# A change to a kernel

A Trainium2 kernel in raw Bass. Each change is traced through the code before it is run; then its result is given, and at the end why.

## The inputs

From the reference program:

~~~python
kernel_name = 'mk_flamingo_gated_d1_seqx_r8_a998d9'
~~~

The reference program's inputs, by name, type and shape:

~~~text
x: float32 [4, 256, 256]
ctx_1024: float32 [4, 256, 128]
g_xattn: float32 [1]
g_ffn: float32 [1]
L0_xattn_in_proj_w: float32 [256, 128]
L0_xattn_conv_w: float32 [256, 4]
L0_xattn_conv_b: float32 [256]
L0_xattn_x_proj_w: float32 [40, 256]
L0_xattn_dt_proj_w: float32 [256, 8]
L0_xattn_dt_proj_b: float32 [256]
L0_xattn_A_log: float32 [256, 16]
L0_xattn_D: float32 [256]
L0_ffn_gate_w: float32 [256, 8]
L0_ffn_w0: float32 [8, 256, 512]
L0_ffn_w1: float32 [8, 256, 512]
L0_ffn_wo: float32 [8, 512, 256]
L0_ffn_decoder_segment_ids: int32 [4, 256]
L0_ffn_decoder_positions: int32 [4, 256]
~~~

## The kernel

This version passes the check below. Parts that the changes do not touch are left out, as marked.

~~~python
from contextlib import ExitStack
import numpy as np
import concourse.bass as bass
from concourse import mybir
F32 = mybir.dt.float32
F32R = mybir.dt.float32r
I32 = mybir.dt.int32
U32 = mybir.dt.uint32
ALU = mybir.AluOpType
ACT = mybir.ActivationFunctionType
AX_X = mybir.AxisListType.X
P = 128
B, L, DX = 4, 256, 256
DM, DI, DS, DC, DR = 128, 256, 16, 4, 8
E, MH, TOPK = 8, 512, 2
TOK = B * L
NBLK = TOK // P
NQ = 2
QB = B // NQ
QT = QB * L
QBLK = QT // P
NT = NQ * DS * 2
SLOTS = (TOK * TOPK - E) // P + E
EPS = 1e-5
GATE_AT = (34, 35)
TURN_X_AT, X_OUT_AT, BASE_AT, BASE_OUT_AT = (10, 23), (16, 29), (17, 30), (23, 35)
TURN_GZ_AT, ROUTER_AT, RANKS_AT = 34, 40, 46
RESIDUAL_AT = (37, 38)
VARIANCE_AT = 39
RSTD_AT = 41
BEST_AT = 43
PLACE_AT = 49
ROOT_AT = 41
NORM_AT = (43, 45)
UNROLL = 6
WARM = (2, 3, 1)
SPLITS = tuple((w, e, k) for w, experts in ((1, range(6)), (0, range(E)), (1, range(6, E))) for e in experts for k in range(2))
SPLIT_AT = (4, 7, 10, 13, 16, 20, 24, 28, 32) + tuple(range(34, 64, 2))
POOL_SPLITS = 28
COLS = SLOTS + SLOTS % 2
BC_HI, BC_LO = 32, 64
RING = 4
C_RING = 4
def build(nc, x, ctx_1024, g_xattn, g_ffn, in_proj_w, conv_w, conv_b, x_proj_w, dt_proj_w, dt_proj_b,
          A_log, D, gate_w, w0, w1, wo, out):
    stack = ExitStack()
    with stack:
        def sb(name, shape, dt=F32):
            return stack.enter_context(nc.sbuf_tensor(name, shape, dt))
        def sem(name):
            return stack.enter_context(nc.semaphore(name))
# ... lines 52 to 54 left out
        WO = sb("WO", [P, E, 4, DX])
# ... lines 56 to 58 left out
        def early_part(n):
            taken[0] += n
            return early[:, taken[0] - n:taken[0]]
        ctx_sb = early_part(NBLK * DM).rearrange("p (t d) -> p t d", t=NBLK)
        ctxT = early_part(B * (L + DC - 1)).rearrange("p (b l) -> p b l", b=B)
        tapw = early_part(2 * DC * DM).rearrange("p (h k d) -> p h k d", h=2, k=DC)
# ... lines 65 to 74 left out
        BC = sb("BC", [P, NQ, QT], F32R)
# ... lines 76 to 78 left out
        delta_sb, du_sb = (in_WO(n).rearrange("p e k n -> p (e k n)").rearrange("p (q h t) -> p q h t", q=NQ, h=2) for n in (0, 1))
        zs = in_WO(2).rearrange("p e k n -> p (e k n)").rearrange("p (t d) -> p t d", t=NBLK)
        C_rep = in_WO(3).rearrange("p e k n -> p (e k n)").rearrange("p (r t) -> p r t", r=C_RING)
        sel = sb("sel", [P, 2 * DS], F32R)
        at_dA = nc.sbuf_base
        dA = sb("dA", [P, 2, QT])
# ... lines 85 to 89 left out
        u = sb("u", [P, NQ, 2, QT])
        xn = u[:, :, :, :].rearrange("p q h t -> p (q h t)").rearrange("p (t d) -> p t d", t=NBLK)
        xs = sb("xs", [P, NBLK, DX])
        ident = sb("ident", [P, P])
        ones = sb("ones", [P, P])
        before = sb("before", [P, P])
        Aneg = sb("Aneg", [P, 2, DS])
        xprojT = sb("xprojT", [P, 2, BC_LO + 2 * DS])
        dtw_sb = sb("dtw_sb", [P, 2, DR])
        dtwT = sb("dtwT", [DR, 2, P])
        convw = sb("convw", [P, 2, DC])
        cols = sb("cols", [P, 3, 2])
        scratch = sb("scratch", [1, 1])
        vec_rows = sb("vec_rows", [6, P])
        gates = sb("gates", [P, 2])
        tg = sb("tg", [P, 2])
        stats = sb("stats", [P, 2, NBLK, 6])
        mv = sb("mv", [P, 2, NBLK, 2])
        vare = sb("vare", [P, 2, NBLK])
        std = sb("std", [P, 2, NBLK])
        rstd = sb("rstd", [P, 2, NBLK])
        nmr = sb("nmr", [P, NBLK])
        gate_sb = sb("gate_sb", [P, 2, E])
        lg = sb("lg", [P, QT])
        xproj_sb = lg[0:DR + 2 * DS, 0:DX]
        ended = lg[:, 0:SLOTS * E].rearrange("p (s e) -> p s e", e=E)
        gc, gc_gz = sb("gc", [P, 2, E]), sb("gc_gz", [P, 2, E])
        base = sb("base", [P, NBLK, E])
        logits = sb("logits", [P, NBLK, E])
        top = sb("top", [P, NBLK, 8])
        topi = sb("topi", [P, NBLK, 8], U32)
        topf = sb("topf", [P, NBLK, TOPK])
        iota_e = sb("iota_e", [P, QBLK, E])
        result_id = sb("result_id", [P, NQ, TOPK, QBLK])
# ... lines 124 to 131 left out
        count = sb("count", [P, NQ, E])
        iota_k = sb("iota_k", [P, E, NBLK])
        over = sb("over", [P, E, NBLK])
        tiles = sb("tiles", [P, E])
        tile_end = sb("tile_end", [P, E])
# ... lines 137 to 151 left out
        x_at = sb("x_at", [P, COLS], U32)
        gap = sb("gap", [P, NBLK])
        egap = sb("egap", [P, NBLK])
        eden = sb("eden", [P, NBLK])
        wts = sb("wts", [P, NQ, TOPK, QBLK])
        w_at = sb("w_at", [P, COLS])
        sp_exp = [dA[:, h, :] for h in range(2)] + [tapwT[:, h, :, :].rearrange("p k e -> p (k e)") for h in range(2)]
        delta, du = ([t[:, q, h, :] for q in range(NQ) for h in range(2)] for t in (delta_sb, du_sb))
        hid = dA
        def overlay(name, shape, offset):
            return nc.alloc_sbuf_tensor_at(name, shape, F32R, offset=offset)
        x_tile = [hC[:, 0, i * DX:(i + 1) * DX] for i in range(2)]
        row_hot = overlay("row_hot", [P, NQ * TOPK * QBLK, P], at_states)
        slot_w = overlay("slot_w", [P, 2, NQ * TOPK * QBLK, COLS], at_dA)
        w_hi, w_lo = (overlay(name, [P, NQ * TOPK * QBLK], at_dA + (6 + i) * 512) for i, name in enumerate(("w_hi", "w_lo")))
        slot_id = overlay("slot_id", [P, NQ * TOPK * QBLK, COLS], at_hC + 2 * DX * 4)
        xT_hi_t = overlay("xT_hi", [P, 2, 2, P], at_states + QT * 4)
        xT_lo_t = overlay("xT_lo", [P, 2, 2, P], at_states)
        hidT_hi, hidT_lo = (overlay(n, [P, 4, P], at_states + b * QT * 4) for n, b in (("hidT_hi", 2), ("hidT_lo", 3)))
        WO_hi, WO_lo = (overlay(n, [P, 4, DX], at_u + b * 4 * DX * 4) for n, b in (("WO_hi", 0), ("WO_lo", 1)))
        xT_hi, xT_lo = ([t[:, i, :, :] for i in range(2)] for t in (xT_hi_t, xT_lo_t))
        W0_hi, W1_hi = overlay("W0_hi", [P, E, 2, MH], at_W0_hi), overlay("W1_hi", [P, E, 2, MH], at_W1_hi)
        W0_lo, W1_lo = overlay("W0_lo", [P, E, 2, MH], at_W), overlay("W1_lo", [P, E, 2, MH], at_W + E * 2 * MH * 4)
        y_tile = [lg[:, i * DX:(i + 1) * DX] for i in range(2)]
        dt_lo = xT[0:DR, :, :]
        PD = [stack.enter_context(nc.psum_tensor(f"PD{i}", [P, 512], F32)) for i in range(2)]
        PU = [stack.enter_context(nc.psum_tensor(f"PU{i}", [P, 512], F32)) for i in range(2)]
        PY = stack.enter_context(nc.psum_tensor("PY", [P, 2, QT], F32))
        PZ = [stack.enter_context(nc.psum_tensor(f"PZ{i}", [P, 512], F32)) for i in range(2)]
        bank = [PD[0][:, :], PD[1][:, :], PU[0][:, :], PU[1][:, :], PY[:, 0, :], PY[:, 1, :], PZ[0][:, :], PZ[1][:, :]]
        xprojT_ps = [bank[3][:, h * 64:h * 64 + DR + 2 * DS] for h in range(2)]
        dtwT_ps = [bank[3][0:DR, (h + 1) * P:(h + 2) * P] for h in range(2)]
        cols_ps = bank[3][:, 3 * P:3 * P + 6]
        gate_sum = bank[3][:, 3 * P + 8:3 * P + 8 + E]
        inwT_ps = bank[0][:, 0:2 * P]
        CONV = [bank[i] for i in (0, 1)]
        XI = [bank[i] for i in (2, 4)]
        XD = [bank[i][0:BC_LO + 2 * DS, :] for i in (5, 4)]
        DRAW = [bank[i] for i in (6, 7, 6, 7)]
        DEC, BCR = bank[0:2], bank[2:4]
        LOGITS, RANKS = ((bank[7], bank[7]), (bank[0], bank[1])), (bank[6], bank[2])
        TABLE, WARMED = bank[3], bank[4]
        x_rows = nc.dram_tensor("x_rows", [TOK, DX], F32, kind="Internal").ap()
        ld = {n: sem("ld_" + n) for n in ("ctx", "inw", "convw", "small", "x", "gates", "w", "wo")}
        consts = sem("consts")
        tapw_ok, ctxT_ps, ctxT_ok, tapT_ps, tapT_ok = map(sem, ("tapw_ok", "ctxT_ps", "ctxT_ok", "tapT_ps", "tapT_ok"))
        smallT_ps, small_ok, Aexp_ok, Aneg_ok, sel_ok = map(sem, ("smallT_ps", "small_ok", "Aexp_ok", "Aneg_ok", "sel_ok"))
        tanh_ok, stats_ok, std_ok, rstd_ok, zs_ok = map(sem, ("tanh_ok", "stats_ok", "std_ok", "rstd_ok", "zs_ok"))
        inwT_ps_ok, inwT_ok, xi_ps = map(sem, ("inwT_ps_ok", "inwT_ok", "xi_ps"))
        taps_ok = [sem("taps_ok0"), sem("taps_ok1")]
        conv_ps, u_ok, xd_ps, dt_ok, bc_hi, bc_lo, draw_ps, abs_ok, relu_ok, sp_exp_ok, sp_ln_ok, one_plus, rest_ok, base_ok = map(
            sem, ("conv_ps", "u_ok", "xd_ps", "dt_ok", "bc_hi", "bc_lo", "draw_ps", "abs_ok", "relu_ok", "sp_exp_ok", "sp_ln_ok",
                  "one_plus", "rest_ok", "base_ok"))
        delta_ok, du_ok = sem("delta_ok"), sem("du_ok")
        dec_clear, b_ps, c_ps, c_ok = sem("dec_clear"), sem("b_ps"), sem("c_ps"), sem("c_ok")
        skip_ok, gz_ok, turned_ps = sem("skip_ok"), sem("gz_ok"), sem("turned_ps")
        exp_done, dbu_done, scan_done, hc_done, y_done = map(sem, ("exp_done", "dbu_done", "scan_done", "hc_done", "y_done"))
        row_f_ok = sem("row_f_ok")
        x_stored, row_hot_ok, slot_id_ok, table_ps, y_at_ok, x_at_ok = map(
            sem, ("x_stored", "row_hot_ok", "slot_id_ok", "table_ps", "y_at_ok", "x_at_ok"))
        x2_ok, stats2_ok, std2_ok, rstd2_ok, xn_ok, logit_ps = map(
            sem, ("x2_ok", "stats2_ok", "std2_ok", "rstd2_ok", "xn_ok", "logit_ps"))
        gc_ok, xT_turned, xT_kept, base_ps, base_kept = map(
            sem, ("gc_ok", "xT_turned", "xT_kept", "base_ps", "base_kept"))
        route, mask_ok, rank_ps, rank_out, egap_ok, slots_ok = map(
            sem, ("route", "mask_ok", "rank_ps", "rank_out", "egap_ok", "slots_ok"))
        W_hi_ok, W_lo_pool, W_lo_dve, xT_split = map(sem, ("W_hi_ok", "W_lo_pool", "W_lo_dve", "xT_split"))
        w_hi_ok, w_lo_ok = sem("w_hi_ok"), sem("w_lo_ok")
        gap_ok, cols_ok, table_set = sem("gap_ok"), sem("cols_ok"), sem("table_set")
        x_in = [sem("x_in0"), sem("x_in1")]
        xT_ps, xT_ok, g_ps, u_ps, silu_ok, hid_ok, hidT_ps, hidT_ok, hidT_split, WO_ok, WO_split, y_ps, y_sb = map(
            sem, ("xT_ps", "xT_ok", "g_ps", "u_ps", "silu_ok", "hid_ok", "hidT_ps", "hidT_ok", "hidT_split", "WO_ok", "WO_split",
                  "y_ps", "y_sb"))
        y_out = [sem("y_out0"), sem("y_out1")]
        slot_hot_ok, wts_ok, slot_w_ok, w_at_ps, w_at_ok = map(sem, ("slot_hot_ok", "wts_ok", "slot_w_ok", "w_at_ps", "w_at_ok"))
        stored = sem("stored")
        block = stack.enter_context(nc.Block())
        def whole_part(i):
            w, e, k = SPLITS[i]
            return (W0, W1)[w][:, e, k, :]
        def hi_part(i):
            w, e, k = SPLITS[i]
            return (W0_hi, W1_hi)[w][:, e, k, :]
        def lo_part(i):
            w, e, k = SPLITS[i]
            return (W0_lo, W1_lo)[w][:, e, k, :]
        def rows_hot(eng, q):
            n = TOPK * QBLK
            rf = row_f[:, q, :, :].rearrange("p k t -> p (k t)").rearrange("p (n o) -> p n o", o=1).to_broadcast((P, n, P))
            ri = iota_row[:, :].rearrange("p (o r) -> p o r", o=1).to_broadcast((P, n, P))
            eng.wait_ge(row_f_ok, q + 1)
            eng.tensor_tensor(row_hot[:, q * n:(q + 1) * n, :], ri, rf, ALU.is_equal).then_inc(row_hot_ok, 1)
        def delta_and_du(eng, c):
            eng.wait_ge(sp_ln_ok, c + 1)
            eng.wait_ge(base_ok, c + 1)
            eng.tensor_tensor(delta[c], sp_ln[c], sp_rest[c], ALU.add).then_inc(delta_ok, 1)
            eng.wait_ge(delta_ok, c + 1)
            eng.tensor_tensor(du[c], delta[c], u[:, c // 2, c % 2, :], ALU.mult).then_inc(du_ok, 1)
        @block.sync
        def _(sp):
# ... lines 252 to 260 left out
            def store_rows(q):
                sp.wait_ge(xn_ok, QBLK * (q + 1))
                sp.dma_start(x_rows[q * QT:(q + 1) * QT, :].rearrange("(t p) d -> p t d", p=P),
                             xn[:, q * QBLK:(q + 1) * QBLK, :]).then_inc(x_stored, 16)
                sp.wait_ge(x2_ok, (q + 1) * QB)
                sp.dma_start(out[q * QT:(q + 1) * QT, :].rearrange("(t p) d -> p t d", p=P),
                             xs[:, q * QBLK:(q + 1) * QBLK, :]).then_inc(stored, 16)
            def load_WO(n):
                for e in range(2 * n, 2 * n + 2):
                    sp.dma_start(WO[:, e, :, :], wo[e].rearrange("(k p) n -> p k n", p=P)).then_inc(ld["wo"], 16)
# ... lines 271 to 283 left out
        def _(pool):
# ... lines 285 to 289 left out
            pool.wait_ge(consts, 2)
            pool.tensor_tensor(sel[:, :], ident[:, BC_HI:BC_HI + 2 * DS], ident[:, BC_LO:BC_LO + 2 * DS], ALU.add).then_inc(sel_ok, 1)
            pool.memset(ones[:, :], 1.0).then_inc(consts, 1)
            pool.memset(before[:, :], 1.0).then_inc(consts, 1)
# ... lines 294 to 297 left out
            pool.memset(carry[:, :, 0:1], 0.0).then_inc(consts, 1)
            for tab, pattern in ((iota_e, [[0, QBLK], [1, E]]), (iota_c, [[0, 1], [1, COLS]]), (iota_k, [[0, E], [P, NBLK]]),
                                 (iota_s, [[1, SLOTS], [0, E]])):
                pool.iota(tab[:, :, :], pattern=pattern, base=0, channel_multiplier=0,
# ... lines 302 to 308 left out
            def softplus_base(c):
                pool.wait_ge(relu_ok, c + 1)
                pool.wait_ge(rest_ok, c + 1)
                pool.tensor_tensor(sp_rest[c], sp_relu[c], sp_rest[c], ALU.subtract).then_inc(base_ok, 1)
            def lower(i):
                pool.wait_ge(W_hi_ok, i + 1)
                pool.tensor_tensor(lo_part(i), whole_part(i), hi_part(i), ALU.subtract).then_inc(W_lo_pool, 1)
            def times_C(at, end):
                for n in range(at, end):
                    pair = n // 2
                    pool.wait_ge(c_ok, pair + 1)
                    pool.wait_ge(scan_done, n + 1)
                    if n >= 2:
                        pool.wait_ge(y_done, n - 1)
                    pool.tensor_tensor(hC[:, n % 2, :], states[:, n % RING, :], C_rep[:, pair % C_RING, :], ALU.mult).then_inc(hc_done, 1)
                    if n in SPLIT_AT:
                        lower(SPLIT_AT.index(n))
# ... lines 326 to 336 left out
            def x_gather(s):
                if s >= 2:
                    pool.wait_ge(xT_ps, s - 1)
                pool.indirect_dma_start(out=x_tile[s % 2], out_offset=None, in_=x_rows,
                                        in_offset=bass.IndirectOffsetOnAxis(ap=x_at[:, s:s + 1], axis=0)).then_inc(x_in[s % 2], 16)
            for s in range(4):
                x_gather(s)
            pool.wait_ge(stored, 16 * NQ)
            for s in range(SLOTS):
                if s + 4 < SLOTS:
                    x_gather(s + 4)
                if s:
                    pool.wait_ge(y_out[1 - s % 2], 16 * ((s + 1) // 2))
                pool.wait_ge(y_sb, s + 1)
                pool.indirect_dma_start(out=out, out_offset=bass.IndirectOffsetOnAxis(ap=y_at[:, s:s + 1], axis=0),
                                        in_=y_tile[s % 2], in_offset=None, compute_op=ALU.add).then_inc(y_out[s % 2], 16)
        @block.scalar
        def _(act):
            for v, vec in enumerate((conv_b, dt_proj_b, D)):
                act.dma_start(vec_rows[2 * v:2 * v + 2, :], vec.rearrange("(h p) -> h p", p=P)).then_inc(ld["small"], 16)
            act.dma_start(xproj_sb[:, :], x_proj_w).then_inc(ld["small"], 16)
            act.dma_start(dtw_sb[:, :, :], dt_proj_w.rearrange("(h p) r -> p h r", p=P)).then_inc(ld["small"], 16)
            act.dma_start(Aneg[:, :, :], A_log.rearrange("(h p) n -> p h n", p=P)).then_inc(ld["small"], 16)
            act.dma_start(gate_sb[:, :, :], gate_w.rearrange("(k p) e -> p k e", p=P)).then_inc(ld["small"], 16)
            for i, gv in enumerate((g_xattn, g_ffn)):
                act.dma_start(gates[:, i:i + 1], gv.rearrange("(a n) -> a n", a=1).to_broadcast((P, 1))).then_inc(ld["gates"], 16)
            act.wait_ge(inwT_ps_ok, 1)
            act.activation(inwT, inwT_ps, ACT.Copy).then_inc(inwT_ok, 1)
            for h in range(2):
                act.wait_ge(tapT_ps, h + 1)
                act.activation(tapwT[:, h, :, :].rearrange("p k e -> p (k e)"), bank[6 + h], ACT.Copy).then_inc(tapT_ok, 1)
            act.wait_ge(ld["gates"], 32)
            act.activation(tg[:, :], gates[:, :], ACT.Tanh).then_inc(tanh_ok, 1)
            act.wait_ge(stats_ok, NBLK * 2 + 1)
            act.activation(std[:, 0, :], vare[:, 0, :], ACT.Sqrt).then_inc(std_ok, 1)
            act.wait_ge(cols_ok, 1)
            def normed(blocks):
                act.wait_ge(rstd2_ok, 2 * (blocks[-1] // QBLK + 1))
                for i in blocks:
                    act.activation(xn[:, i, :], xs[:, i, :], ACT.Identity, bias=nmr[:, i:i + 1],
                                   scale=rstd[:, 1, i:i + 1]).then_inc(xn_ok, 1)
            def x_out(q):
                for k in range(2):
                    act.wait_ge(xT_turned, 2 * q + k + 1)
                    if q:
                        act.wait_ge(base_ps, q)
                    act.activation(xT[:, k, :], PZ[k][:, :], ACT.Copy).then_inc(xT_kept, 1)
            def base_out(q):
                act.wait_ge(base_ps, q + 1)
                act.activation(base[:, q * QBLK:(q + 1) * QBLK, :].rearrange("p t e -> p (t e)"), PZ[0][:, 0:QBLK * E], ACT.Copy).then_inc(base_kept, 1)
            def upper(i):
                act.activation(hi_part(i), whole_part(i), ACT.Copy).then_inc(W_hi_ok, 1)
            def silu_u(c):
                q, h = divmod(c, 2)
                if q:
                    act.wait_ge(taps_ok[h], DC)
                else:
                    act.wait_ge(conv_ps, c + 1)
                act.activation(u[:, q, h, :], u[:, q, h, :] if q else CONV[c], ACT.Silu, bias=cols[:, 0, h:h + 1]).then_inc(u_ok, 1)
            def silu_z(i):
                act.activation(zs[:, i, :], xs[:, i, :], ACT.Silu, bias=nmr[:, i:i + 1],
                               scale=rstd[:, 0, i:i + 1]).then_inc(zs_ok, 1)
            act.wait_ge(rstd_ok, 2)
            for i in range(2):
                silu_z(i)
            silu_u(0)
            for i in range(2, 7):
                silu_z(i)
            for c in range(1, 2 * NQ):
                silu_u(c)
            silu_z(7)
            act.preload_act_table_set("natural_log_exp_and_others")
            act.wait_ge(ld["small"], 16 * 7)
            act.activation(Aneg[:, :, :], Aneg[:, :, :], ACT.Exp).then_inc(Aexp_ok, 1)
            def magnitude(c):
                act.wait_ge(relu_ok, c + 1)
                act.activation(sp_exp[c], DRAW[c], ACT.Abs, bias=cols[:, 1, c % 2:c % 2 + 1]).then_inc(abs_ok, 1)
            def exponent(c):
                act.wait_ge(abs_ok, c + 1)
                act.activation(sp_exp[c], sp_exp[c], ACT.Exp, scale=-1.0).then_inc(sp_exp_ok, 1)
            def logarithm(c):
                act.wait_ge(sp_exp_ok, c + 1)
                act.activation(sp_ln[c], sp_exp[c], ACT.Ln, bias=1.0).then_inc(sp_ln_ok, 1)
            def rows_hi(q):
                act.wait_ge(dt_ok, q + 1)
                act.wait_ge(consts, 3)
                act.activation(BC[0:BC_LO + 2 * DS, q, :], XD[q], ACT.Copy).then_inc(bc_hi, 1)
            def decay(at, end):
                for n in range(at, end):
                    q, pair, h = n // (2 * DS), n // 2, n % 2
                    if n in X_OUT_AT:
                        x_out(X_OUT_AT.index(n))
                    if n in BASE_OUT_AT:
                        base_out(BASE_OUT_AT.index(n))
                    if n in SPLIT_AT:
                        if n == SPLIT_AT[0]:
                            act.wait_ge(ld["w"], 16 * 2 * E)
                        if SPLITS[SPLIT_AT.index(n)] == (0, 0, 0):
                            act.wait_ge(delta_ok, 2 * NQ)
                            act.wait_ge(sp_ln_ok, 2 * NQ)
                        upper(SPLIT_AT.index(n))
                    if h == 0:
                        act.wait_ge(c_ps, pair + 1)
                        if pair >= C_RING:
                            act.wait_ge(hc_done, 2 * (pair - C_RING + 1))
                        act.activation(C_rep[:, pair % C_RING, :], BCR[(pair + 1) % 2], ACT.Copy).then_inc(c_ok, 1)
                    act.wait_ge(delta_ok, 2 * q + h + 1)
                    if n >= 2:
                        act.wait_ge(scan_done, n - 1)
                    act.activation(DEC[n % 2].rearrange("p (b l) -> p b l", b=QB)[:, :, 1:L],
                                   delta[2 * q + h].rearrange("p (b l) -> p b l", b=QB)[:, :, 1:L],
                                   ACT.Exp, scale=Aneg[:, h, pair % DS:pair % DS + 1]).then_inc(exp_done, 1)
            def root(q):
                act.wait_ge(stats2_ok, (q + 1) * (2 * QBLK + 1))
                act.activation(std[:, 1, q * QBLK:(q + 1) * QBLK], vare[:, 1, q * QBLK:(q + 1) * QBLK], ACT.Sqrt).then_inc(std2_ok, 1)
            rows_hi(0)
            rows_hi(1)
            magnitude(0)
            magnitude(1)
            exponent(0)
            exponent(1)
            logarithm(0)
            logarithm(1)
            act.wait_ge(Aneg_ok, 1)
            act.wait_ge(dec_clear, 2)
            decay(0, 4)
            magnitude(2)
            decay(4, 5)
            magnitude(3)
            decay(5, 6)
            exponent(2)
            decay(6, 7)
            exponent(3)
            decay(7, 8)
            logarithm(2)
            decay(8, 9)
            logarithm(3)
            decay(9, ROOT_AT)
            root(0)
            act.preload_act_table_set("natural_log_exp_and_others")
            decay(ROOT_AT, NORM_AT[0])
            normed((0, 1))
            decay(NORM_AT[0], NORM_AT[1])
            normed((2, 3))
            decay(NORM_AT[1], NT)
            act.wait_ge(exp_done, NT)
            act.activation(scratch[:, :], std[0:1, 0, 0:1], ACT.Sqrt).then_inc(table_set, 1)
            act.wait_ge(b_ps, NT // 2)
            act.wait_ge(c_ps, NT // 2)
            for i in range(len(SPLIT_AT), len(SPLITS)):
                upper(i)
            root(1)
            normed(range(QBLK, NBLK))
            act.wait_ge(gap_ok, 1)
            act.activation(egap[:, :], gap[:, :], ACT.Exp).then_inc(egap_ok, 1)
            act.wait_ge(table_set, 1)
            act.activation(scratch[:, :], std[0:1, 0, 0:1], ACT.Silu).then_inc(table_set, 1)
            act.wait_ge(ld["wo"], 16 * E)
            act.wait_ge(x_stored, 16 * NQ)
            def xT_out(s, i):
                act.wait_ge(xT_ps, s + 1)
                if not (isinstance(s, int) and s < 2):
                    act.wait_ge(u_ps, s - 1)
                act.activation(xT_hi[i].rearrange("p k t -> p (k t)"), bank[6][:, i * DX:(i + 1) * DX], ACT.Copy).then_inc(xT_ok, 1)
            def silu(s, i):
                act.wait_ge(g_ps, s + 1)
                if not (isinstance(s, int) and s < 2):
                    act.wait_ge(hidT_ps, s - 1)
                act.activation(hid[:, i, :], bank[i][:, :], ACT.Silu).then_inc(silu_ok, 1)
            def hidT_out(s, i):
                act.wait_ge(hidT_ps, s + 1)
                if not (isinstance(s, int) and s < 1):
                    act.wait_ge(y_ps, s)
                act.activation(hidT_hi[:, :, :].rearrange("p k t -> p (k t)"), bank[4 + i], ACT.Copy).then_inc(hidT_ok, 1)
            def WO_out(s):
                expert = act.value_load(slot_tab[0:1, bass.ds(s, 1)], min_val=0, max_val=E - 1)
                if not (isinstance(s, int) and s < 1):
                    act.wait_ge(y_ps, s)
                for h in range(2):
                    cut = slice(2 * h, 2 * h + 2)
                    act.activation(WO_hi[:, cut, :].rearrange("p k n -> p (k n)"),
                                   WO[:, bass.ds(expert, 1), cut, :].rearrange("p o k n -> p (o k n)"), ACT.Copy).then_inc(WO_ok, 1)
            def y_out_of_bank(s, i, reused):
                act.wait_ge(y_ps, s + 1)
                if reused is not None:
                    act.wait_ge(y_out[i], reused)
                act.activation(y_tile[i], bank[7][:, i * DX:(i + 1) * DX], ACT.Copy,
                               scale=w_at[:, bass.ds(s, 1)]).then_inc(y_sb, 1)
            def expert_tile(s, i, reused):
                hidT_out(s, i)
                if not (isinstance(s, int) and s + 2 >= SLOTS):
                    xT_out(s + 2, i)
                if not (isinstance(s, int) and s < 1):
                    y_out_of_bank(s - 1, 1 - i, reused)
                if not (isinstance(s, int) and s + 1 >= SLOTS):
                    silu(s + 1, 1 - i)
                    WO_out(s + 1)
# ... lines 534 to 548 left out
        def _(pe):
            pe.wait_ge(consts, 3)
            pe.wait_ge(ld["ctx"], 16)
            for t in range(NBLK):
                pe.transpose(bank[4 + t // 4][:, (t % 4) * P:(t % 4 + 1) * P], ctx_sb[:, t, :], ident[:, :]).then_inc(ctxT_ps, 1)
            pe.wait_ge(ld["inw"], 16)
# ... lines 555 to 564 left out
            for h in range(2):
                pe.matmul(XI[h].rearrange("p (b l) -> p b l", b=QB), inwT[:, h * P:(h + 1) * P], ctxT[:, QB:, DC - 1:],
                          start=True, stop=True).then_inc(xi_ps, 1)
            pe.wait_ge(ld["small"], 16 * 7)
            for h in range(2):
                pe.transpose(xprojT_ps[h], xproj_sb[:, h * P:(h + 1) * P], ident[0:DR + 2 * DS, 0:DR + 2 * DS])
                pe.transpose(dtwT_ps[h], dtw_sb[:, h, :], ident[:, :])
            pe.wait_ge(consts, 4)
            for k in range(2):
                pe.matmul(gate_sum, ones[:, :], gate_sb[:, k, :], start=(k == 0), stop=(k == 1))
            pe.transpose(cols_ps, vec_rows[:, :], ident[0:6, 0:6]).then_inc(smallT_ps, 1)
            for h in range(2):
                pe.wait_ge(tapT_ok, h + 1)
                for k in range(DC):
                    mm = pe.matmul(CONV[h].rearrange("p (b l) -> p b l", b=QB), tapwT[:, h, k, :],
                                   ctxT[:, 0:QB, k:k + L], start=(k == 0), stop=(k == DC - 1))
                mm.then_inc(conv_ps, 1)
            def x_dbl(q):
                for h in range(2):
                    mm = pe.matmul(XD[q], xprojT[:, h, :], u[:, q, h, :], start=(h == 0), stop=(h == 1))
                mm.then_inc(xd_ps, 1)
            def delta_raw(q):
                pe.wait_ge(dt_ok, q + 1)
                for h in range(2):
                    if q:
                        pe.wait_ge(abs_ok, h + 1)
                    pe.matmul(DRAW[2 * q + h], dtwT[:, h, :], dt_lo[:, q, :], start=True, stop=True).then_inc(draw_ps, 1)
            pe.wait_ge(small_ok, 4)
            pe.wait_ge(u_ok, 2)
            x_dbl(0)
            pe.wait_ge(u_ok, 4)
            x_dbl(1)
            delta_raw(0)
            def spread_B(pair):
                pe.wait_ge(bc_lo, pair // DS + 1)
                if pair:
                    pe.wait_ge(c_ok, pair)
                pe.matmul(BCR[pair % 2], sel[:, pair % DS:pair % DS + 1].to_broadcast((P, P)), BC[:, pair // DS, :], start=True, stop=True).then_inc(b_ps, 1)
            def spread_C(pair):
                pe.wait_ge(bc_lo, pair // DS + 1)
                if pair:
                    pe.wait_ge(dbu_done, 2 * pair)
                pe.matmul(BCR[(pair + 1) % 2], sel[:, DS + pair % DS:DS + pair % DS + 1].to_broadcast((P, P)), BC[:, pair // DS, :], start=True, stop=True).then_inc(c_ps, 1)
            def sum_states(n):
                q, m, h = n // (2 * DS), n // 2 % DS, n % 2
                pe.wait_ge(hc_done, n + 1)
                if q and m == 0:
                    pe.wait_ge(gz_ok, h + 1)
                pe.matmul(PY[:, h, :], ident[:, :], hC[:, n % 2, :], start=(m == 0), stop=(m == DS - 1)).then_inc(y_done, 1)
            def through(at, end):
                for n in range(at, end):
                    ahead = n // 2 + 2
                    if ahead < NT // 2 and n % 2 == 0:
                        spread_C(ahead)
                    sum_states(n)
                    if ahead + 1 < NT // 2 and n % 2 == 0:
                        spread_B(ahead + 1)
            def turn_x(q):
                if q:
                    pe.wait_ge(base_kept, q)
                else:
                    pe.wait_ge(abs_ok, 2 * NQ)
                for k in range(2):
                    for r in range(QBLK):
                        mm = pe.transpose(PZ[k][:, r * P:(r + 1) * P], xs[:, q * QBLK + r, k * P:(k + 1) * P], ident[:, :])
                    mm.then_inc(xT_turned, 1)
            def base_logits(q):
                pe.wait_ge(xT_kept, 2 * q + 2)
                pe.wait_ge(gc_ok, 1)
                for r in range(QBLK):
                    for k in range(2):
                        mm = pe.matmul(PZ[0][:, r * E:(r + 1) * E], xT[:, k, r * P:(r + 1) * P], gc[:, k, :], start=(k == 0), stop=(k == 1))
                mm.then_inc(base_ps, 1)
# ... lines 638 to 649 left out
            def router(q):
                pe.wait_ge(gc_ok, 2)
                for h in range(2):
                    pe.wait_ge(gz_ok, 2 * q + h + 1)
                    if not q:
                        pe.wait_ge(x2_ok, QB)
                    for r in range(QBLK):
                        at = h * 64 + r * E
                        mm = pe.matmul(LOGITS[q][h][:, at:at + E], zs[:, q * QBLK + 2 * (r // 2) + h, r % 2 * P:(r % 2 + 1) * P],
                                       gc_gz[:, h, :], start=True, stop=True)
                    mm.then_inc(logit_ps, 1)
            def ranks(q):
                pe.wait_ge(mask_ok, q + 1)
                m = mask[:, q, :, :].rearrange("p t e -> p (t e)")
                pe.matmul(RANKS[q][:, 0:QBLK * E], before[:, :], m, start=True, stop=True)
                pe.matmul(RANKS[q][:, 64:64 + QBLK * E], ones[:, :], m, start=True, stop=True).then_inc(rank_ps, 1)
# ... lines 666 to 669 left out
            spread_B(1)
            delta_raw(1)
            spread_C(1)
            spread_B(2)
# ... lines 674 to 688 left out
            def keep_warm(n):
                for _ in range(n):
                    pe.matmul(WARMED, ident[:, :], W1_hi[:, 0, 0, :].bitcast(F32), start=True, stop=True)
# ... lines 692 to 713 left out
            def x_turn(s, i, loaded):
                pe.wait_ge(x_in[i], loaded)
                if not (isinstance(s, int) and s < 1):
                    pe.wait_ge(xT_split, s)
                for k in range(2):
                    mm = pe.transpose(bank[6][:, i * DX + k * P:i * DX + (k + 1) * P], x_tile[i][:, k * P:(k + 1) * P], ident[:, :])
                mm.then_inc(xT_ps, 1)
            def product(hi, lo, dest, i, expert, done):
                terms = [(x, w, k) for x, w in ((xT_hi, hi), (xT_hi, lo), (xT_lo, hi)) for k in range(2)]
                for n, (x, w, k) in enumerate(terms):
                    mm = pe.matmul(dest[i][:, :], x[i][:, k, :], w[:, bass.ds(expert, 1), k, :].rearrange("p o m -> p (o m)"),
                                   start=(n == 0), stop=(n == len(terms) - 1))
                mm.then_inc(done, 1)
            def gate(s, i, expert):
                pe.wait_ge(xT_split, s + 1)
                if not (isinstance(s, int) and s < 2):
                    pe.wait_ge(silu_ok, s - 1)
                product(W0_hi, W0_lo, bank[0:2], i, expert, g_ps)
            def up(s, i, expert):
                if not (isinstance(s, int) and s < 2):
                    pe.wait_ge(hid_ok, s - 1)
                product(W1_hi, W1_lo, bank[2:4], i, expert, u_ps)
            def hid_turn(s, i):
                pe.wait_ge(hid_ok, s + 1)
                if isinstance(s, int) and s < 2:
                    pe.wait_ge(w_at_ok, 2)
                else:
                    pe.wait_ge(hidT_split, s - 1)
                for k in range(4):
                    mm = pe.transpose(bank[4 + i][:, k * P:(k + 1) * P], hid[:, i, k * P:(k + 1) * P], ident[:, :])
                mm.then_inc(hidT_ps, 1)
# ... lines 745 to 758 left out
            def expert_of(s):
                return pe.value_load(slot_tab[0:1, bass.ds(s, 1)], min_val=0, max_val=E - 1)
            def step(s, i, loaded, turn=True, nxt=True):
                if nxt:
                    follows = expert_of(s + 1)
                if turn:
                    x_turn(s + 2, i, loaded)
                hid_turn(s, i)
                if nxt:
                    gate(s + 1, 1 - i, follows)
                    up(s + 1, 1 - i, follows)
                down(s, i)
# ... lines 771 to 786 left out
        def _(dve):
# ... lines 788 to 796 left out
            dve.wait_ge(ld["x"], 16)
            for i in range(NBLK):
                dve.bn_stats(stats[:, 0, i, :], xs[:, i, :]).then_inc(stats_ok, 1)
            dve.wait_ge(stats_ok, NBLK)
            for i in range(NBLK):
                dve.bn_aggr(mv[:, 0, i, :], stats[:, 0, i, :]).then_inc(stats_ok, 1)
            dve.wait_ge(stats_ok, 2 * NBLK)
            dve.tensor_scalar(vare[:, 0, :], mv[:, 0, :, 1], EPS, None, ALU.add).then_inc(stats_ok, 1)
            def tap(h, back):
                q_u = u[:, 1, h, :].rearrange("p (b l) -> p b l", b=QB)
                xi = XI[h].rearrange("p (b l) -> p b l", b=QB)
                w = convw[:, h, DC - 1 - back:DC - back]
                if back == 0:
                    dve.wait_ge(xi_ps, h + 1)
                    dve.tensor_scalar(q_u, xi, w, None, ALU.mult).then_inc(taps_ok[h], 1)
                else:
                    dve.wait_ge(taps_ok[h], back)
                    dve.scalar_tensor_tensor(out=q_u[:, :, back:], in0=xi[:, :, 0:L - back], scalar=w, in1=q_u[:, :, back:],
                                             op0=ALU.mult, op1=ALU.add).then_inc(taps_ok[h], 1)
            tap(0, 0)
            tap(1, 0)
            dve.wait_ge(std_ok, 1)
            dve.reciprocal(rstd[:, 0, :], std[:, 0, :]).then_inc(rstd_ok, 1)
            dve.wait_ge(rstd_ok, 1)
            dve.scalar_tensor_tensor(out=nmr[:, :], in0=mv[:, 0, :, 0], scalar=-1.0, in1=rstd[:, 0, :],
                                     op0=ALU.mult, op1=ALU.mult).then_inc(rstd_ok, 1)
            dve.wait_ge(smallT_ps, 1)
            dve.tensor_copy(cols[:, :, :].rearrange("p v h -> p (v h)"), cols_ps).then_inc(cols_ok, 1)
            dve.memset(xprojT[:, :, DR:BC_HI], 0.0).then_inc(small_ok, 1)
            for h in range(2):
                dve.tensor_copy(xprojT[:, h, 0:DR], xprojT_ps[h][:, 0:DR])
                src = xprojT_ps[h][:, DR:DR + 2 * DS].rearrange("p (o n) -> p o n", o=1).to_broadcast((P, 2, 2 * DS))
                dve.tensor_copy(xprojT[:, h, BC_HI:].rearrange("p (r n) -> p r n", r=2), src).then_inc(small_ok, 1)
            dve.tensor_copy(dtwT[:, :, :].rearrange("r h e -> r (h e)"), bank[3][0:DR, P:3 * P]).then_inc(small_ok, 1)
            for back in range(1, DC):
                for h in range(2):
                    tap(h, back)
            dve.scalar_tensor_tensor(out=gc[:, :, :], in0=gate_sum.rearrange("p (o e) -> p o e", o=1).to_broadcast((P, 2, E)), scalar=-1.0 / DX,
                                     in1=gate_sb[:, :, :], op0=ALU.mult, op1=ALU.add).then_inc(gc_ok, 1)
            dve.wait_ge(gc_ok, 1)
            dve.tensor_scalar(gc_gz[:, :, :], gc[:, :, :], tg[:, 0:1], None, ALU.mult).then_inc(gc_ok, 1)
            def dt_out(q):
                dve.wait_ge(xd_ps, q + 1)
                dve.tensor_copy(dt_lo[:, q, :], XD[q][0:DR, :]).then_inc(dt_ok, 1)
            def rows_lo(q):
                dve.wait_ge(bc_hi, q + 1)
                rows = slice(BC_LO, BC_LO + 2 * DS)
                dve.tensor_tensor(BC[rows, q, :], XD[q][rows, :], BC[rows, q, :], ALU.subtract).then_inc(bc_lo, 1)
            def relu(c):
                dve.wait_ge(draw_ps, c + 1)
                dve.tensor_scalar(sp_relu[c], DRAW[c], cols[:, 1, c % 2:c % 2 + 1], 0.0, ALU.add, ALU.max).then_inc(relu_ok, 1)
            def rounding(c):
                dve.wait_ge(sp_exp_ok, c + 1)
                dve.tensor_scalar(sp_rest[c], sp_exp[c], 1.0, None, ALU.add).then_inc(one_plus, 1)
                dve.wait_ge(one_plus, c + 1)
                dve.scalar_tensor_tensor(out=sp_rest[c], in0=sp_rest[c], scalar=1.0, in1=sp_exp[c],
                                         op0=ALU.subtract, op1=ALU.subtract).then_inc(rest_ok, 1)
            dt_out(0)
            dt_out(1)
            relu(0)
            relu(1)
            rows_lo(0)
            dve.wait_ge(Aexp_ok, 1)
            dve.tensor_scalar(Aneg[:, :, :], Aneg[:, :, :], -1.0, None, ALU.mult).then_inc(Aneg_ok, 1)
            rows_lo(1)
            for i in range(2):
                dve.memset(DEC[i].rearrange("p (b l) -> p b l", b=QB)[:, :, 0:1], 0.0).then_inc(dec_clear, 1)
            rounding(0)
            rounding(1)
            delta_and_du(dve, 0)
            delta_and_du(dve, 1)
            def drive(n):
                q, pair, h = n // (2 * DS), n // 2, n % 2
                dve.wait_ge(b_ps, pair + 1)
                dve.wait_ge(du_ok, 2 * q + h + 1)
                if n >= RING:
                    dve.wait_ge(hc_done, n - RING + 1)
                dve.tensor_tensor(states[:, n % RING, :], BCR[pair % 2], du[2 * q + h], ALU.mult).then_inc(dbu_done, 1)
            def scan(n):
                dve.wait_ge(exp_done, n + 1)
                dve.wait_ge(dbu_done, n + 1)
                dve.tensor_tensor_scan(states[:, n % RING, :], DEC[n % 2], states[:, n % RING, :], 0.0,
                                       ALU.mult, ALU.add).then_inc(scan_done, 1)
            def through(at, end):
                for n in range(at, end):
                    if n + 1 < NT:
                        drive(n + 1)
                    scan(n)
            def gated(q, h, it):
                dve.wait_ge(y_done, NT // NQ * q + 2 * DS - 1 + h)
                if it:
                    dve.wait_ge(gz_ok, it)
                yb = PY[:, bass.ds(h, 1), :].rearrange("p o t -> p (o t)")
                uh = u[:, q, bass.ds(h, 1), :].rearrange("p o t -> p (o t)")
                dve.scalar_tensor_tensor(out=yb, in0=uh, scalar=cols[:, 2, bass.ds(h, 1)], in1=yb,
                                         op0=ALU.mult, op1=ALU.add).then_inc(skip_ok, 1)
                dve.wait_ge(skip_ok, it + 1)
                zh = zs[:, :, :].rearrange("p (r h) l -> p h r l", h=2)[:, bass.ds(h, 1), 2 * q:2 * q + 2, :].rearrange("p o r l -> p (o r) l")
                dve.tensor_tensor(zh, yb.rearrange("p (r l) -> p r l", r=QB), zh, ALU.mult).then_inc(gz_ok, 1)
            def residual(q, r):
                b = q * QB + r
                dve.wait_ge(turned_ps, b + 1)
                xb = xs[:, 2 * b:2 * b + 2, :].rearrange("p t d -> p (t d)")
                dve.scalar_tensor_tensor(out=xb, in0=PZ[r][:, :], scalar=tg[:, 0:1], in1=xb,
                                         op0=ALU.mult, op1=ALU.add).then_inc(x2_ok, 1)
                dve.wait_ge(x2_ok, b + 1)
                for i in range(2 * b, 2 * b + 2):
                    dve.bn_stats(stats[:, 1, i, :], xs[:, i, :]).then_inc(stats2_ok, 1)
            def variance(q):
                base = q * (2 * QBLK + 1)
                cut = slice(q * QBLK, (q + 1) * QBLK)
                dve.wait_ge(stats2_ok, base + QBLK)
                for i in range(q * QBLK, (q + 1) * QBLK):
                    dve.bn_aggr(mv[:, 1, i, :], stats[:, 1, i, :]).then_inc(stats2_ok, 1)
                dve.wait_ge(stats2_ok, base + 2 * QBLK)
                dve.tensor_scalar(vare[:, 1, cut], mv[:, 1, cut, 1], EPS, None, ALU.add).then_inc(stats2_ok, 1)
            def normed(q):
                cut = slice(q * QBLK, (q + 1) * QBLK)
                dve.wait_ge(std2_ok, q + 1)
                dve.reciprocal(rstd[:, 1, cut], std[:, 1, cut]).then_inc(rstd2_ok, 1)
                dve.wait_ge(rstd2_ok, 2 * q + 1)
                dve.scalar_tensor_tensor(out=nmr[:, cut], in0=mv[:, 1, cut, 0], scalar=-1.0, in1=rstd[:, 1, cut],
                                         op0=ALU.mult, op1=ALU.mult).then_inc(rstd2_ok, 1)
            steps = [0]
            def link(ins):
                ins.then_inc(route, 1)
                steps[0] += 1
                dve.wait_ge(route, steps[0])
# ... lines 925 to 951 left out
            def mark(ins):
                ins.then_inc(route, 1)
                steps[0] += 1
                return steps[0]
            def need(step):
                dve.wait_ge(route, step)
            def places(q):
# ... lines 959 to 980 left out
                if last:
                    need(counted)
                    cnt = count[:, 1, :].rearrange("p (e o) -> p e o", o=1).to_broadcast((P, E, NBLK))
                    exceeded = mark(dve.tensor_tensor(over[:, :, :], cnt, iota_k[:, :, :], ALU.is_gt))
                need(before_block)
# ... lines 986 to 995 left out
                    need(tiled)
                    ends = mark(dve.tensor_tensor_scan(tile_end[:, :], ones[:, 0:E], tiles[:, :], 0.0, ALU.mult, ALU.add))
                need(chosen)
                flat = lambda t: t[:, q, :, :].rearrange("p k t -> p (k t)")
                summed = mark(dve.tensor_reduce(flat(rank_f), hot_q.rearrange("p k t e -> p (k t) e"), AX_X, ALU.add))
                if last:
                    need(ends)
                    starts = mark(dve.tensor_tensor(first_slot[:, :], tile_end[:, :], tiles[:, :], ALU.subtract))
                need(summed)
                whole = mark(dve.tensor_copy(rank_i[:, q, :, :], rank_f[:, q, :, :]))
                if last:
                    need(starts)
                    hot_n = hot[:, :, :, :, :].rearrange("p q k t e -> p (q k t) e")
                    first = mark(dve.tensor_tensor(first_of[:, :, :], hot_n, first_slot[:, :].rearrange("p (o e) -> p o e", o=1).to_broadcast((P, n, E)), ALU.mult))
                need(whole)
                in_tile = mark(dve.tensor_scalar(row_i[:, q, :, :], rank_i[:, q, :, :], P - 1, None, ALU.bitwise_and))
                before_it = mark(dve.tensor_scalar(tile_i[:, q, :, :], rank_i[:, q, :, :], P.bit_length() - 1, None, ALU.logical_shift_right))
                if last:
                    need(first)
                    slots = mark(dve.tensor_reduce(slot_of[:, :], first_of[:, :, :], AX_X, ALU.add))
                need(before_it)
                before_it = mark(dve.tensor_copy(rank_f[:, q, :, :], tile_i[:, q, :, :]))
                dve.tensor_copy(row_f[:, q, :, :], row_i[:, q, :, :]).then_inc(row_f_ok, 1)
                if last:
                    need(max(slots, before_it))
                    link(dve.tensor_tensor(slot_of[:, :], slot_of[:, :], of_n(rank_f), ALU.add))
                    wide = lambda t: t.rearrange("p (n o) -> p n o", o=1).to_broadcast((P, n, COLS))
                    dve.tensor_tensor(slot_w[:, 0, :, :], iota_c[:, :, :].to_broadcast((P, n, COLS)), wide(slot_of[:, :]), ALU.is_equal).then_inc(slot_hot_ok, 1)
                    dve.wait_ge(slot_hot_ok, 1)
                    dve.tensor_tensor(slot_id[:, :, :], slot_w[:, 0, :, :].bitcast(F32), wide(of_n(result_id)), ALU.mult).then_inc(slot_id_ok, 1)
            drive(0)
            through(0, 2)
            relu(2)
            through(2, 3)
            relu(3)
            through(3, 8)
            rounding(2)
            through(8, 9)
            rounding(3)
            through(9, 14)
            delta_and_du(dve, 2)
            through(14, 16)
            delta_and_du(dve, 3)
            through(16, GATE_AT[0])
            gated(0, 0, 0)
            through(GATE_AT[0], GATE_AT[1])
            gated(0, 1, 1)
            through(GATE_AT[1], RESIDUAL_AT[0])
            residual(0, 0)
            through(RESIDUAL_AT[0], RESIDUAL_AT[1])
            residual(0, 1)
            through(RESIDUAL_AT[1], VARIANCE_AT)
            variance(0)
            through(VARIANCE_AT, RSTD_AT)
            normed(0)
            through(RSTD_AT, BEST_AT)
            best_two(0)
            through(BEST_AT, PLACE_AT)
            places(0)
            through(PLACE_AT, NT)
            gated(1, 0, 2)
            gated(1, 1, 3)
# ... lines 1058 to 1097 left out
            def split_x(s, i):
                dve.wait_ge(xT_ok, s + 1)
                dve.tensor_tensor(xT_lo[i].rearrange("p k t -> p (k t)"), bank[6][:, i * DX:(i + 1) * DX],
                                  xT_hi[i].rearrange("p k t -> p (k t)"), ALU.subtract).then_inc(xT_split, 1)
            def hidden(s, i):
                dve.wait_ge(silu_ok, s + 1)
                dve.wait_ge(u_ps, s + 1)
                dve.tensor_tensor(hid[:, i, :], bank[2 + i][:, :], hid[:, i, :], ALU.mult).then_inc(hid_ok, 1)
            def split_hidT(s, i):
                dve.wait_ge(hidT_ok, s + 1)
                dve.tensor_tensor(hidT_lo[:, :, :].rearrange("p k t -> p (k t)"), bank[4 + i],
                                  hidT_hi[:, :, :].rearrange("p k t -> p (k t)"), ALU.subtract).then_inc(hidT_split, 1)
            def split_WO(s):
                expert = dve.value_load(slot_tab[0:1, bass.ds(s, 1)], min_val=0, max_val=E - 1)
                for h in range(2):
                    cut = slice(2 * h, 2 * h + 2)
                    dve.wait_ge(WO_ok, 2 * s + h + 1)
                    dve.tensor_tensor(WO_lo[:, cut, :].rearrange("p k n -> p (k n)"),
                                      WO[:, bass.ds(expert, 1), cut, :].rearrange("p o k n -> p (o k n)"),
                                      WO_hi[:, cut, :].rearrange("p k n -> p (k n)"), ALU.subtract).then_inc(WO_split, 1)
# ... lines 1118 to 1138 left out
INPUTS = ("x", "ctx_1024", "g_xattn", "g_ffn", "L0_xattn_in_proj_w", "L0_xattn_conv_w", "L0_xattn_conv_b",
          "L0_xattn_x_proj_w", "L0_xattn_dt_proj_w", "L0_xattn_dt_proj_b", "L0_xattn_A_log", "L0_xattn_D",
          "L0_ffn_gate_w", "L0_ffn_w0", "L0_ffn_w1", "L0_ffn_wo")
def kernel(**inputs):
# ... lines 1143 to 1146 left out
    for name in INPUTS:
        a = np.ascontiguousarray(inputs[name])
        arrays["in_" + name] = a
        args.append(nc.dram_tensor("in_" + name, a.shape, mybir.dt.from_np(a.dtype), kind="ExternalInput").ap())
    out = nc.dram_tensor("out", (TOK + P, DX), F32, kind="ExternalOutput").ap()
# ... lines 1152 to 1155 left out
~~~

## The check

Each version is built for the chip and then run in the instruction-level simulator with its race detector on. The run must end, and the outputs must be finite and agree with the reference within bounds. A version can fail by a data race, a semaphore race, a deadlock, NaN or inf, wrong values, a read of memory that it has not written, or a refusal by the build. The simulator fills memory that was never written with NaN and refuses most reads of bytes that still belong to an earlier tile. The race detector takes semaphore waits and drains, with what follows from them, as order. Queue order serves between TensorE's matmuls and transposes, except in the row-tile case below; on another engine it does not order a compute instruction's write after an earlier compute instruction's read, whatever the distance. It also counts as data races, when nothing orders them, two engines on one PSUM bank and 32-partition quadrant, reads included; two matmuls from different row tiles of one tiling mode into one bank and quadrant; and two Pool instructions in which different Q7 cores both read or both write the same 16 partitions, the cores being counted from each operand's start partition. A wait on an engine's compute instruction covers its earlier compute instructions. Most reads of SBUF or PSUM bytes last written under another tensor's name are refused, padding included.

## Change 1, to the kernel above

~~~diff
--- before.py
+++ after.py
@@ -185,8 +185,8 @@
         gate_sum = bank[3][:, 3 * P + 8:3 * P + 8 + E]
         inwT_ps = bank[0][:, 0:2 * P]
         CONV = [bank[i] for i in (0, 1)]
-        XI = [bank[i] for i in (2, 4)]
-        XD = [bank[i][0:BC_LO + 2 * DS, :] for i in (5, 4)]
+        XI = [bank[i] for i in (2, 5)]
+        XD = [bank[i][0:BC_LO + 2 * DS, :] for i in (4, 5)]
         DRAW = [bank[i] for i in (6, 7, 6, 7)]
         DEC, BCR = bank[0:2], bank[2:4]
         LOGITS, RANKS = ((bank[7], bank[7]), (bank[0], bank[1])), (bank[6], bank[2])
@@ -218,6 +218,7 @@
         W_hi_ok, W_lo_pool, W_lo_dve, xT_split = map(sem, ("W_hi_ok", "W_lo_pool", "W_lo_dve", "xT_split"))
         w_hi_ok, w_lo_ok = sem("w_hi_ok"), sem("w_lo_ok")
         gap_ok, cols_ok, table_set = sem("gap_ok"), sem("cols_ok"), sem("table_set")
+        silu_table = sem("silu_table")
         x_in = [sem("x_in0"), sem("x_in1")]
         xT_ps, xT_ok, g_ps, u_ps, silu_ok, hid_ok, hidT_ps, hidT_ok, hidT_split, WO_ok, WO_split, y_ps, y_sb = map(
             sem, ("xT_ps", "xT_ok", "g_ps", "u_ps", "silu_ok", "hid_ok", "hidT_ps", "hidT_ok", "hidT_split", "WO_ok", "WO_split",
@@ -369,7 +370,6 @@
             act.activation(tg[:, :], gates[:, :], ACT.Tanh).then_inc(tanh_ok, 1)
             act.wait_ge(stats_ok, NBLK * 2 + 1)
             act.activation(std[:, 0, :], vare[:, 0, :], ACT.Sqrt).then_inc(std_ok, 1)
-            act.wait_ge(cols_ok, 1)
             def normed(blocks):
                 act.wait_ge(rstd2_ok, 2 * (blocks[-1] // QBLK + 1))
                 for i in blocks:
@@ -388,6 +388,7 @@
                 act.activation(hi_part(i), whole_part(i), ACT.Copy).then_inc(W_hi_ok, 1)
             def silu_u(c):
                 q, h = divmod(c, 2)
+                act.wait_ge(cols_ok, 1)
                 if q:
                     act.wait_ge(taps_ok[h], DC)
                 else:
@@ -396,15 +397,16 @@
             def silu_z(i):
                 act.activation(zs[:, i, :], xs[:, i, :], ACT.Silu, bias=nmr[:, i:i + 1],
                                scale=rstd[:, 0, i:i + 1]).then_inc(zs_ok, 1)
+            act.wait_ge(std_ok, 1)
+            act.activation(scratch[:, :], std[0:1, 0, 0:1], ACT.Silu).then_inc(silu_table, 1)
+            silu_u(0)
             act.wait_ge(rstd_ok, 2)
-            for i in range(2):
-                silu_z(i)
-            silu_u(0)
-            for i in range(2, 7):
+            for i in range(3):
                 silu_z(i)
             for c in range(1, 2 * NQ):
                 silu_u(c)
-            silu_z(7)
+            for i in range(3, NBLK):
+                silu_z(i)
             act.preload_act_table_set("natural_log_exp_and_others")
             act.wait_ge(ld["small"], 16 * 7)
             act.activation(Aneg[:, :, :], Aneg[:, :, :], ACT.Exp).then_inc(Aexp_ok, 1)
@@ -450,13 +452,13 @@
                 act.wait_ge(stats2_ok, (q + 1) * (2 * QBLK + 1))
                 act.activation(std[:, 1, q * QBLK:(q + 1) * QBLK], vare[:, 1, q * QBLK:(q + 1) * QBLK], ACT.Sqrt).then_inc(std2_ok, 1)
             rows_hi(0)
-            rows_hi(1)
             magnitude(0)
             magnitude(1)
             exponent(0)
             exponent(1)
             logarithm(0)
             logarithm(1)
+            rows_hi(1)
             act.wait_ge(Aneg_ok, 1)
             act.wait_ge(dec_clear, 2)
             decay(0, 4)
@@ -480,6 +482,7 @@
             normed((2, 3))
             decay(NORM_AT[1], NT)
             act.wait_ge(exp_done, NT)
+            act.wait_ge(silu_table, 1)
             act.activation(scratch[:, :], std[0:1, 0, 0:1], ACT.Sqrt).then_inc(table_set, 1)
             act.wait_ge(b_ps, NT // 2)
             act.wait_ge(c_ps, NT // 2)
@@ -592,9 +595,9 @@
             pe.wait_ge(small_ok, 4)
             pe.wait_ge(u_ok, 2)
             x_dbl(0)
+            delta_raw(0)
             pe.wait_ge(u_ok, 4)
             x_dbl(1)
-            delta_raw(0)
             def spread_B(pair):
                 pe.wait_ge(bc_lo, pair // DS + 1)
                 if pair:
@@ -852,19 +855,16 @@
                 dve.scalar_tensor_tensor(out=sp_rest[c], in0=sp_rest[c], scalar=1.0, in1=sp_exp[c],
                                          op0=ALU.subtract, op1=ALU.subtract).then_inc(rest_ok, 1)
             dt_out(0)
-            dt_out(1)
             relu(0)
             relu(1)
             rows_lo(0)
             dve.wait_ge(Aexp_ok, 1)
             dve.tensor_scalar(Aneg[:, :, :], Aneg[:, :, :], -1.0, None, ALU.mult).then_inc(Aneg_ok, 1)
-            rows_lo(1)
             for i in range(2):
                 dve.memset(DEC[i].rearrange("p (b l) -> p b l", b=QB)[:, :, 0:1], 0.0).then_inc(dec_clear, 1)
             rounding(0)
             rounding(1)
-            delta_and_du(dve, 0)
-            delta_and_du(dve, 1)
+            dt_out(1)
             def drive(n):
                 q, pair, h = n // (2 * DS), n // 2, n % 2
                 dve.wait_ge(b_ps, pair + 1)
@@ -1023,7 +1023,10 @@
                     dve.tensor_tensor(slot_w[:, 0, :, :], iota_c[:, :, :].to_broadcast((P, n, COLS)), wide(slot_of[:, :]), ALU.is_equal).then_inc(slot_hot_ok, 1)
                     dve.wait_ge(slot_hot_ok, 1)
                     dve.tensor_tensor(slot_id[:, :, :], slot_w[:, 0, :, :].bitcast(F32), wide(of_n(result_id)), ALU.mult).then_inc(slot_id_ok, 1)
+            delta_and_du(dve, 0)
             drive(0)
+            delta_and_du(dve, 1)
+            rows_lo(1)
             through(0, 2)
             relu(2)
             through(2, 3)
~~~

### Trace

1. The hunks in order.
- XI moves from banks (2, 4) to (2, 5); XD moves from banks (5, 4) to (4, 5).
- A new semaphore `silu_table` is made.
- ACT: `act.wait_ge(cols_ok, 1)` goes from after the Sqrt into `silu_u`.
- ACT: a Silu on `scratch` after `std_ok` 1; `silu_u(0)` comes before the `rstd_ok` wait; `silu_z(0..2)`, `silu_u(1..3)`, `silu_z(3..7)`.
- ACT: `rows_hi(1)` goes after `logarithm(1)`.
- ACT: `act.wait_ge(silu_table, 1)` before the late Sqrt on `scratch`.
- PE: `delta_raw(0)` goes before `x_dbl(1)`.
- DVE: `dt_out(1)` goes after the roundings; `delta_and_du(0)`, `drive(0)`, `delta_and_du(1)`, `rows_lo(1)` follow the definitions.

2. Banks 4 and 5 early. ctx transposes write `bank[4 + t // 4]`, t 0..7, so banks 4 and 5. They are copied out under `ctxT_ok` (lines partly unprinted). XI[1] in bank 5 now reads `ctxT[:, QB:, DC - 1:]`, that is batches 2 and 3, the images of blocks 4..7, which come from bank 5. Before, XI[0] in bank 2 and XI[1] in bank 4. Is bank 5 drained before XI[1] is written? The XI matmul needs ctxT of batches 2 and 3, whose copies read bank 5, so any wait sufficient for its data also drains bank 5. That closes by data dependence.

3. XD[0] in bank 4: `x_dbl(0)` writes bank 4 after `u_ok` 2. Bank 4's previous user is the ctx transposes of t 0..3, copied into batches 0 and 1 of ctxT. Those copies precede the conv matmul, which reads `ctxT[:, 0:QB, k:k+L]`, on PE earlier; and `u_ok` 2 follows `conv_ps` 2. Closed. XD[1] in bank 5: XI[1] was written there and is read by DVE taps h=1, up to `taps_ok[1]` = 4. `x_dbl(1)` waits `u_ok` 4; `silu_u(3)` waits `taps_ok[1]` >= DC = 4. All tap reads of bank 5 are done by then. The chain holds.

4. Does XD[0] in bank 4 collide with anyone while DVE taps read bank 5? Different banks; before, XI[1] and XD[1] shared bank 4 likewise. Bank 4 readers afterwards: `dt_out(0)` on DVE and `rows_hi(0)` on ACT. `rows_hi` waits `dt_ok` q+1, after the DVE read. `rows_lo(0)` waits `bc_hi` 1. Serial within bank 4. For bank 5: `dt_out(1)` then `rows_hi(1)` under `dt_ok` 2, then `rows_lo(1)` under `bc_hi` 2. Serial.

5. PY overwriting: PY[:, h] is bank 4 + h. `sum_states(0)` with h=0 writes bank 4, n=1 writes bank 5. Old order had `rows_lo(1)` well ahead of the scans. Now the DVE order is `drive(0)`, `delta_and_du(1)`, `rows_lo(1)`, `through(0,2)`. `sum_states(0)` waits `hc_done` 1, which waits `scan_done` 1; scan(0) on DVE follows `rows_lo(1)` and `rows_lo(0)`. A wait on an engine's compute instruction covers its earlier compute instructions, so bank 5 is read before PE writes it. ACT `rows_hi(1)` precedes through `bc_hi`. Closed.

6. The spread of B and C: `spread_B(0)` waits `bc_lo` 1, which `rows_lo(0)` supplies. `spread_C(0)` also. `spread_B(1)`, `spread_C(1)` need pair // DS + 1 = 1. Pair 16 needs `bc_lo` 2. Increments from one DVE in order. BC[:, 0] and BC[:, 1] are distinct. BCR is banks 2, 3: `spread_B(0)` writes bank 2, where XI[0] lay; `u_ok` 4 covers taps(0) (`silu_u(2)` waits `taps_ok[0]` 4), and PE waits `u_ok` 4 before `x_dbl(1)`. `spread_C(0)` writes bank 3, read by DVE copies of gate_sum and others; the gc instruction precedes `dt_out(0)` on DVE, and `bc_lo` 1 covers it. Closed.

7. The BC zero-rows question: `rows_hi` writes `BC[0:96]`, `sel` has all 128 partitions; the matmul reads `BC[:, q, :]` with 128 partitions. Partitions 96..127 are filled elsewhere in unprinted lines, unchanged by the diff.

8. `dt_lo = xT[0:DR, :, :]`: `dt_out(q)` writes `dt_lo[:, q, :]`. `delta_raw(1)` waits `dt_ok` 2 on PE. PE order: x_dbl(0), delta_raw(0), x_dbl(1), `spread_B(0)` and `spread_C(0)` presumably in the unprinted lines, then `spread_B(1)`, `delta_raw(1)`. `spread_B(1)` waits `c_ok` 1; `spread_C(1)` waits `dbu_done` 2.
`dt_ok` 2 comes from `dt_out(1)`, after `rounding(1)` on DVE. That needs `sp_exp_ok` 2, hence `draw_ps` 2, from `delta_raw(0)`, which is ahead of everything. No cycle.

9. Deadlock trace on ACT and DVE. ACT: `rows_hi(0)` needs `dt_ok` 1; magnitudes need `relu_ok` 1, 2 (DVE after `dt_out(0)`, with `draw_ps` 1, 2); exponents, logarithms; `rows_hi(1)` needs `dt_ok` 2. DVE: dt_out(0), relu(0), relu(1), rows_lo(0) (`bc_hi` 1), Aneg (`Aexp_ok` 1, issued before rows_hi(0)), memsets, roundings, dt_out(1) (`xd_ps` 2 after `u_ok` 4), delta(0) needs `sp_ln_ok` 1 and `base_ok` 1 (Pool after `rest_ok`). `drive(0)` needs `b_ps` 1. PE gives it after `bc_lo` 1. `delta_and_du(1)`, then `rows_lo(1)` needs `bc_hi` 2 from ACT, which waits nothing beyond `dt_ok` 2. ACT then waits `Aneg_ok`, `dec_clear` 2; decay(0) needs `c_ps` 1, `delta_ok` 1. PE: `spread_C(0)` with pair 0 waits only `bc_lo` 1. `scan(0)` needs `exp_done` 1. `through(0,2)` first issues `drive(1)`, needing `b_ps` 1 and `du_ok` 2. No cycle.

10. DEC memsets: banks 0 and 1, column 0 of each batch, once CONV. CONV[0], CONV[1] are read by `silu_u(0)`, `silu_u(1)` on ACT; DVE has seen `Aexp_ok`, a later ACT instruction. Covered. inwT_ps in bank 0 is earlier still.

11. DRAW banks 6, 7: `delta_raw(0)` earlier now. Former users are the tapw transposes, copied by ACT under `tapT_ok`, which PE awaits before the conv. `dt_ok` 1 waited. `dtwT` is under `small_ok` 4. `relu` reads `cols`, DVE's own write: DVE wrote it long before, and `dt_out(0)` waits `xd_ps` 1, which rests on `small_ok` 4, an increment of DVE after cols. Ordered. ACT `magnitude` bias cols: `cols_ok` in `silu_u`.
`delta_raw(0)` writes bank 6 while nothing else uses it. `relu(0)` read and `magnitude(0)` are serial through `relu_ok`; bank 7 likewise.

12. sp_exp[0..1] is dA, sp_exp[2..3] is tapwT, unchanged. sp_relu, sp_rest, sp_ln regions lie in unprinted lines. Might one of them alias something whose lifetime the reorder lengthens? Candidates are zs, u, xs, ctxT: `silu_z(3..7)` writes zs later, but all precede `rows_hi(0)` on ACT. `relu(0)` on DVE can now run while ACT does `silu_u(1..3)` and `silu_z(3..7)`: `x_dbl(0)` needs only `u_ok` 2. Before, `relu(0)` needed `dt_out(1)`, that is `u_ok` 4 and all taps. The DVE's taps precede it in program order in any case. sp_relu writes by DVE could overlap what ACT reads (xs, u) or writes (zs), or what PE reads: ctxT is last read by conv, covered by `u_ok` 2, while XI matmuls precede on PE. Being delta temporaries, with `delta_sb` and `du_sb` in WO 0, 1 and zs in WO 2, the printed `in_WO` slots are disjoint from zs; u and xs are live later, so cannot host them.

13. `dt_lo` aliasing xT, `dt_out(0)` earlier: xT is a region whose declaration is unprinted; x_out writes xT at n=16 on ACT, after `magnitude(3)`, hence after `delta_raw(1)` read it. Fine.

14. The ACT start. `silu_u(0)` before `rstd_ok`: waits `cols_ok` 1 and `conv_ps` 1, output u[:, 0, 0]. Does DVE need something of it? DVE order: reciprocal (std_ok), nmr, cols (`smallT_ps`). PE conv needs `tapT_ok`, already issued. No cycle. Is u, overlapped with xn, or `WO` overlays, live? Same write, slightly earlier; tap writes u[:, 1]. `rstd_ok` 2 precedes `cols_ok` on DVE anyway, so ordering is not weakened at all: the cols copy follows nmr.

15. The `scratch` Silu reads `std[0:1, 0, 0:1]` under `std_ok` 1, written by ACT Sqrt. The output scratch [1,1] is written again by Sqrt after `silu_table` 1, then by Silu after `table_set` 1. `std_ok` is also awaited by DVE at 1; one increment. `silu_table` has one incrementer. Legal fp32 SBUF operands, finite positive std.

16. The `tanh_ok` increment and gc_gz: not touched. `xs` used by silu_z: xs loaded before `stats_ok`; residual rewriting xs at n=37 and gated using zs follow far later through exp_done. `turn_gz` is partly unprinted, untouched.

17. `delta_and_du` c=0, 1 moved with `du` in order: `delta_ok` 1, 2; `du_ok` 1, 2. `drive(0)` needs `du_ok` 1; `drive(1)` needs `du_ok` 2. c=2, 3 later, same engine. states slot 0 is first written by `drive(0)`, now before `rows_lo(1)`. Could `at_states` overlap sp temporaries of c=1? If sp_ln[1] or sp_rest[1] lay in states, `drive(0)` would clobber slot 0 before delta(1) reads it. Declarations of sp_relu, sp_rest, sp_ln are in omitted lines. Calls for c=2, 3 run while states ring is in use, yet c=0, 1 might use different storage, as sp_exp does (dA against tapwT). The printed lines show no such alias, and the diff's deliberate split around `drive(0)` does not prove it either way.

18. hC and dA: sp_exp[1] in dA is not written by drive or Pool's hC product. Fine.

19. Weighing: no cycle, race or bank conflict on printed lines. The riskiest new access is XD[1]'s bank 5 being read late by `rows_lo(1)` against PY; scan(0) after it on DVE with `scan_done` closes it. The residual risk is the unseen placement of sp_rest and sp_ln against states. The forecast is a pass.

Verdict before the run: it passes the check (chance of passing: 77 in 100).

### Result

The version passed the check. It also gave the right result on a Trainium2 chip.

## Why change 1 passed

A near version failed with a data race:

~~~text
RaceCondition: Single-core race (core 0)
READ(std) without proper synchronization with prior op WRITE(std) which is Activation instruction #14, but this READ is only synchronized with Activation instructions through #0.
Prior Instruction I-683 : ACT Activation wait:S[stats_ok]>=17 out=[dt.float32@std_set:[[16, 128], [1, 8]]] in=[dt.float32@vare_set:[[16, 128], [1, 8]], 0, 1, 0] func=ActivationFunctionType.Sqrt  update:S[std_ok]++1
Current Instruction I-684 : ACT Activation out=[dt.float32@scratch_set:[[1, 1], [1, 1]]] in=[dt.float32@std_set:[[16, 1], [1, 1]], 0, 1, 0] func=ActivationFunctionType.Silu  update:S[silu_table]++1
~~~

From that version to this one:

~~~diff
--- before.py
+++ after.py
@@ -398,4 +398,5 @@
                 act.activation(zs[:, i, :], xs[:, i, :], ACT.Silu, bias=nmr[:, i:i + 1],
                                scale=rstd[:, 0, i:i + 1]).then_inc(zs_ok, 1)
+            act.wait_ge(std_ok, 1)
             act.activation(scratch[:, :], std[0:1, 0, 0:1], ACT.Silu).then_inc(silu_table, 1)
             silu_u(0)
~~~

The place most easily broken is the new table-loading activation on ACT: `act.activation(scratch[:, :], std[0:1, 0, 0:1], ACT.Silu)` stands directly behind the Sqrt that writes `std[:, 0, :]`. `act.wait_ge(std_ok, 1)` keeps it right, because that Sqrt makes the only increment of `std_ok`. The near version lacks just this line. Its message names both sides: I-683 writes `std` and updates `std_ok`; I-684 reads `std` and updates `silu_table` with no wait.

The message decides that ACT queue order is not enough for this read. The Trainium skill, on the Vector engine, says likewise that a same-engine read after a write needs a semaphore, and reports a stale read for a ScalarE accumulator output used as the next `scale`.

The second write of `scratch`, by the late Sqrt, is ordered by `act.wait_ge(silu_table, 1)`.

The bank moves also hold. `silu_u(3)` waits for `taps_ok[1]` at 4 and `x_dbl(1)` waits for `u_ok` 4, so bank 5 is free before XD[1]. `rows_lo(1)` precedes `scan(0)` on DVE, so `hc_done` 1 orders its bank 5 read before `sum_states`.

The trace in hindsight. The forecast was right. Step 15 decided it: the Silu on `scratch` reads `std` "under `std_ok` 1", the wait whose removal made the near version race. Step 15 gave it a clause, while step 19 ranked bank 5 as the riskiest access. Step 8 is false in "which is ahead of everything": `delta_raw(0)` stands after `x_dbl(0)` and needs `dt_ok` 1, hence `xd_ps` 1; the absence of a cycle still follows. Step 12 is false in letting `relu(0)` run beside `silu_u(1)`: `x_dbl(0)` waits for `u_ok` 2, so `silu_u(1)` is done first, and of those it lists only `silu_u(2..3)` and `silu_z(3..7)` can overlap it. Steps 2, 7 and 12 leaned on left-out lines, as did step 17. The pass settles for the simulator step 17's doubt about `states` and the softplus buffers.

To carry over. When an activation is added only to bring in a table early, check that its dummy input is waited for even if the same engine wrote it just before, and that its dummy output is ordered with the next write of that buffer.
